# A change to a kernel

A Trainium2 kernel in raw Bass. Each change is traced through the code before it is run; then its result is given, and at the end why.

## The inputs

From the reference program:

~~~python
kernel_name = 'mk_xattn_ffn_d2_seqx_r8_2cc354'
~~~

The reference program's inputs, by name, type and shape:

~~~text
x: float32 [2, 512, 128]
ctx_1024: float32 [2, 77, 128]
L0_xattn_Wq: float32 [128, 128]
L0_xattn_bq: float32 [128]
L0_xattn_Wk: float32 [128, 128]
L0_xattn_bk: float32 [128]
L0_xattn_Wv: float32 [128, 128]
L0_xattn_bv: float32 [128]
L0_xattn_scale: float32 [1, 1, 128]
L0_ffn_Wr: float32 [8, 128]
L0_ffn_W1: float32 [8, 512, 128]
L0_ffn_W2: float32 [8, 128, 256]
L1_xattn_Wq: float32 [128, 128]
L1_xattn_Wkv: float32 [128, 256]
L1_ffn_W1: float32 [512, 128]
L1_ffn_b1: float32 [512]
L1_ffn_W2: float32 [128, 512]
L1_ffn_b2: float32 [128]
~~~

## The kernel

This version passes the check below. Parts that the changes do not touch are left out, as marked.

~~~python
import concourse.bass as bass
from concourse import mybir
from contextlib import ExitStack
import numpy as np
P = 128
B, N_TOK, C = 2, 512, 128
CTX = 77
HEADS = 16
HEAD_DIM = C // HEADS
EXPERTS, FFN = 8, 256
TILES = N_TOK // P
CHUNKS_PER_EXPERT = FFN // P
CHUNKS = EXPERTS * CHUNKS_PER_EXPERT
FF1 = 4 * C
# ... lines 15 to 20 stand in the diff
PACK = {}
_at = 0
for _name, _width in (("ctxT", B * CTX), ("Wkv0", 2 * C), ("Wq0", C), ("scale_bq", 2), ("ident", C),
                      ("Wkv1", 2 * C), ("Wq1T", C), ("WrT", EXPERTS), ("b1", FF1_CHUNKS), ("b2", 1),
                      ("kv_mask", KV_COLS), ("iota", EXPERTS)):
    PACK[_name] = (_at, _at + _width)
    _at += _width
PACK_COLS = _at
ROW_COLS = 2 * 2 * C + C
def build(nc, x, pack, rows, w1, w2, ternary_w, out):
# ... lines 31 to 33 left out
    with ctx:
        def sb(name, shape, dt=f32):
            return ctx.enter_context(nc.sbuf_tensor(name, shape, dt))
        def sem(name):
            return ctx.enter_context(nc.semaphore(name))
        def bank(name):
            return ctx.enter_context(nc.psum_tensor(name, [P, 512], f32))
        def per_half(name, shape, dt=f32):
            return [sb(f"{name}_{h}", shape, dt) for h in range(B)]
        small = sb("small", [P, PACK_COLS])
        row_sb = sb("row_sb", [1, ROW_COLS])
        w1_raw = sb("w1_raw", [P, RAW, 2 * FFN])
        w2_raw = sb("w2_raw", [P, RAW, CHUNKS_PER_EXPERT, C])
        tw_raw = sb("tw_raw", [P, 2, FF1])
        x_in = per_half("x_in", [P, TILES, C])
        def packed(name):
            a, b = PACK[name]
            return small[:, a:b]
        ctxT, ident = packed("ctxT"), packed("ident")
        w1_hi = sb("w1_hi", [P, EXPERTS, 2 * FFN], f32r)
        w1_lo = sb("w1_lo", [P, EXPERTS, 2 * FFN], f32r)
# ... lines 55 to 59 left out
        ones = sb("ones", [P, P])
# ... lines 61 to 96 left out
        xn1T = per_half("xn1T", [P, N_TOK])
        q_relu = [sb("q_relu", [P, N_TOK])] * B
        q_act = [sb("q_act", [P, N_TOK])] * B
        q_sq = per_half("q_sq", [P, N_TOK])
        q_cube = per_half("q_cube", [P, N_TOK])
        q_six = per_half("q_six", [P, N_TOK])
        q_rec = per_half("q_rec", [P, TILES])
        q_ratio = per_half("q_ratio", [P, TILES])
        q_inv = per_half("q_inv", [P, TILES])
# ... lines 106 to 113 stand in the diff
        top8_at = per_half("top8_at", [P, TILES, 8], u32)
        gap = per_half("gap", [P, TILES])
        gap_tanh = per_half("gap_tanh", [P, TILES])
        top_w = per_half("top_w", [P, 2, TILES])
        pick = per_half("pick", [P, 2, TILES, EXPERTS])
        pick_w = per_half("pick_w", [P, 2, TILES, EXPERTS])
        route = per_half("route", [P, TILES, EXPERTS])
        route_hl = per_half("route_hl", [P, TILES, 2 * EXPERTS], f32r)
        routeT = per_half("routeT", [2 * EXPERTS, N_TOK], f32r)
        moeT = [sb("moeT", [P, N_TOK])] * B
        x2 = per_half("x2", [P, TILES, C])
        xn3T = [sb("xn3T", [P, N_TOK])] * B
        s_max = per_half("s_max", [P, TILES])
        s_shift = [sb("s_shift", [P, TILES, CTX])] * B
        s_exp = per_half("s_exp", [P, TILES, CTX])
        s_sum = per_half("s_sum", [P, TILES])
        s_inv = per_half("s_inv", [P, TILES])
        probsT = [sb("probsT", [CTX, N_TOK])] * B
        x3 = x1
        xn4_hi = per_half("xn4_hi", [P, N_TOK], f32r)
        xn4_lo = per_half("xn4_lo", [P, N_TOK], f32r)
        yT = q_six
        SG, SW, AB, HL = 3, 3, 3, 4
        silu_g = [sb(f"silu_g_{i}", [P, N_TOK]) for i in range(SG)]
        gated = [sb(f"gated_{i}", [P, N_TOK]) for i in range(SW)]
        hid = [sb(f"hid_{i}", [P, N_TOK]) for i in range(AB)]
        hid_hi = [sb(f"hid_hi_{i}", [P, N_TOK], f32r) for i in range(HL)]
        hid_lo = [sb(f"hid_lo_{i}", [P, N_TOK], f32r) for i in range(HL)]
        route_b = [sb(f"route_b_{i}", [P, N_TOK]) for i in range(2)]
        gelu = [q_relu[0], q_act[0], q_sq[0], q_sq[1]]
        gelu_hi, gelu_lo = hid_hi, hid_lo
        gate_ps = [bank("gate_ps_0"), bank("gate_ps_1")]
        val_ps = [bank("val_ps_0"), bank("val_ps_1")]
        acc_ps = bank("acc_ps")
# ... lines 148 to 153 stand in the diff
        small_in, rows_in, tw_in = sem("small_in"), sem("rows_in"), sem("tw_in")
        x_loaded = [sem(f"x_loaded_{h}") for h in range(B)]
        w1_in = [sem(f"w1_in_{e}") for e in range(EXPERTS)]
        w2_in = [sem(f"w2_in_{e}") for e in range(EXPERTS)]
        ones_set, powers_set, v_ones_set = sem("ones_set"), sem("powers_set"), sem("v_ones_set")
        scale_row_ps, scale_read = sem("scale_row_ps"), sem("scale_read")
        sp_ln_ready, sp_ready = sem("sp_ln_ready"), sem("sp_ready")
        kv_ps_ready, kv_read = sem("kv_ps_ready"), sem("kv_read")
        k_div_ready, k_sq_ready, k_cube_ready, k_six_ready = (
            sem("k_div_ready"), sem("k_sq_ready"), sem("k_cube_ready"), sem("k_six_ready"))
        k_ratio_ready, k_factor_ready, k_feat_ready = (
            sem("k_ratio_ready"), sem("k_factor_ready"), sem("k_feat_ready"))
        kvh_ps_ready, kvh_ready = sem("kvh_ps_ready"), sem("kvh_ready")
        k1T_ps_ready, k1T_ready = sem("k1T_ps_ready"), sem("k1T_ready")
        wqk_ps_ready, wqk_ready = sem("wqk_ps_ready"), sem("wqk_ready")
        v1_ps_ready, v1_ready = sem("v1_ps_ready"), sem("v1_ready")
        abs_ready, abs_ps_ready, tern_ready, select_ready = (
            sem("abs_ready"), sem("abs_ps_ready"), sem("tern_ready"), sem("select_ready"))
        w_hi_ready, w_lo_ready = sem("w_hi_ready"), sem("w_lo_ready")
        var_ready, rstd_ready, ln_ready, lnT_ps_ready = (
            [sem(f"{name}_{i}") for i in LN] for name in ("var_ready", "rstd_ready", "ln_ready", "lnT_ps_ready"))
        xn1T_ready, q_ps_ready, q_relu_ready, q_act_ready = (
            sem("xn1T_ready"), sem("q_ps_ready"), sem("q_relu_ready"), sem("q_act_ready"))
        q_sq_ready, q_cube_ready, q_six_ready = (
# ... lines 178 to 184 stand in the diff
            sem("route_ready"), sem("routeT_ps_ready"), sem("routeT_ready"))
        spread_ready, route_b_ready = sem("spread_ready"), sem("route_b_ready")
        gate_ready, val_ready = sem("gate_ready"), sem("val_ready")
        silu_ready, gated_ready, hid_ready = sem("silu_ready"), sem("gated_ready"), sem("hid_ready")
        hid_hi_ready, hid_lo_ready, w2_done = sem("hid_hi_ready"), sem("hid_lo_ready"), sem("w2_done")
        acc_ready, moeT_ready, moe_ps_ready, x2_ready = (
            sem("acc_ready"), sem("moeT_ready"), sem("moe_ps_ready"), sem("x2_ready"))
        xn3T_ready, score_ps_ready, s_shift_ready, s_exp_ready = (
            sem("xn3T_ready"), sem("score_ps_ready"), sem("s_shift_ready"), sem("s_exp_ready"))
        probsT_ps_ready, probsT_ready = sem("probsT_ps_ready"), sem("probsT_ready")
        att1_ps_ready, x3_ready = sem("att1_ps_ready"), sem("x3_ready")
        xn4_hi_ready, xn4_lo_ready = sem("xn4_hi_ready"), sem("xn4_lo_ready")
        ff_ps_ready, gelu_ready, gelu_hi_ready, gelu_lo_ready = (
            sem("ff_ps_ready"), sem("gelu_ready"), sem("gelu_hi_ready"), sem("gelu_lo_ready"))
        y_ps_ready, y_ready, y_stored = sem("y_ps_ready"), sem("y_ready"), sem("y_stored")
        dve_chain, act_chain, pool_chain = sem("dve_chain"), sem("act_chain"), sem("pool_chain")
        def ln_index(layer, h, which):
            return 4 * layer + 2 * h + which
        block = ctx.enter_context(nc.Block())
        @block.sync
        def _(sp_q):
            sp_q.dma_start(x_in[0][:, :, :], x[0].rearrange("(p t) c -> p t c", t=TILES)).then_inc(x_loaded[0], 16)
            sp_q.dma_start(row_sb[:, :], rows).then_inc(rows_in, 16)
            sp_q.dma_start(small[:, :], pack).then_inc(small_in, 16)
            sp_q.dma_start(x_in[1][:, :, :], x[1].rearrange("(p t) c -> p t c", t=TILES)).then_inc(x_loaded[1], 16)
            for e in range(EXPERTS):
# ... lines 211 to 216 left out
            for h in range(B):
                sp_q.wait_ge(y_ready, h + 1)
                sp_q.dma_start(out[:, h, :], yT[h][:, :]).then_inc(y_stored, 16)
            sp_q.wait_ge(y_stored, 16 * B)
        @block.gpsimd
        def _(pool):
            nc.gpsimd.memset(ones[:, :], 1.0).then_inc(ones_set, 1)
# ... lines 224 to 233 left out
                nc.gpsimd.tensor_tensor(k_factor[:, :], k_ratio[:, :], half_power[0:CTX, 0:B],
                                        ALU.pow).then_inc(k_factor_ready, 1)
            def q_root(h):
# ... lines 237 to 246 stand in the diff
                pool.wait_ge(gated_ready, n + 1)
                pool.wait_ge(route_b_ready, n // CHUNKS_PER_EXPERT + 1)
                if n >= AB:
                    pool.wait_ge(hid_lo_ready, n - AB + 1)
                nc.gpsimd.tensor_tensor(hid[n % AB][:, :], gated[n % SW][:, :],
                                        route_b[(n // CHUNKS_PER_EXPERT) % 2][:, :],
                                        ALU.mult).then_inc(hid_ready, 1)
            def ff_round(h, c):
                k = FF1_CHUNKS * h + c
                pool.wait_ge(gelu_ready, k + 1)
                if h:
                    pool.wait_ge(y_ps_ready, h)
                else:
# ... lines 260 to 281 stand in the diff
            for c in range(FF1_CHUNKS):
                ff_round(0, c)
            rstd(ln_index(1, 1, 1))
            for c in range(FF1_CHUNKS):
                ff_round(1, c)
        @block.scalar
        def _(act):
            def w_hi(e):
                act.wait_ge(w1_in[e], 16)
                nc.scalar.activation(w1_hi[:, e, :], w1_raw[:, e % RAW, :], ACT.Copy).then_inc(w_hi_ready, 1)
                act.wait_ge(w2_in[e], 16)
                nc.scalar.activation(w2_hi[:, e, :, :], w2_raw[:, e % RAW, :, :], ACT.Copy).then_inc(w_hi_ready, 1)
            def softplus():
                act.wait_ge(scale_row_ps, 1)
                nc.scalar.activation(sp_in[:, 0:C], gate_ps[1][:, 0:C], ACT.Copy).then_inc(act_chain, 1)
                act.wait_ge(small_in, 16)
                a, _b = PACK["scale_bq"]
                nc.scalar.activation(sp_in[:, C:C + 1], small[:, a:a + 1], ACT.Copy).then_inc(scale_read, 1)
# ... lines 300 to 305 left out
                nc.scalar.activation(sp_ln[:, :], sp_exp[:, :], ACT.Ln, bias=1.0).then_inc(sp_ln_ready, 1)
            def k_squares(src, dst, ready, row, done):
                act.wait_ge(ready, 1)
                for b in range(B):
                    nc.scalar.activation(dst[:, b, :], src[:, b, :], ACT.Square,
                                         accum_out=k_sums[:, row, b:b + 1]).then_inc(done, 1)
            def ctx1_reads():
                act.wait_ge(k1T_ps_ready, 1)
                nc.scalar.activation(k1T[:, :], val_ps[0][:, 0:B * CTX], ACT.Copy).then_inc(k1T_ready, 1)
                act.wait_ge(v1_ps_ready, 1)
                nc.scalar.activation(v1[:, :, :], val_ps[1][0:CTX, 0:B * C].rearrange("p (b c) -> p b c", b=B),
                                     ACT.Copy).then_inc(v1_ready, 1)
            def wqk_read():
                act.wait_ge(wqk_ps_ready, 1)
                nc.scalar.activation(wq_k1T[:, :], val_ps[0][:, 0:B * CTX], ACT.Copy).then_inc(wqk_ready, 1)
# ... lines 321 to 327 left out
            def copy_T(dst, src, i, done):
                act.wait_ge(lnT_ps_ready[i], 1)
                nc.scalar.activation(dst[:, :], src[:, :], ACT.Copy).then_inc(done, 1)
            def q_first(h):
                act.wait_ge(q_ps_ready, h + 1)
                act.wait_ge(sp_ready, 1)
                nc.scalar.activation(q_relu[h][:, :], q_ps[h][:, :], ACT.Relu, bias=bq_inv_sp[:, :],
                                     scale=inv_sp[:, C:C + 1]).then_inc(q_relu_ready, 1)
            def q_square(h):
                act.wait_ge(q_act_ready, h + 1)
                nc.scalar.activation(q_sq[h][:, :], q_act[h][:, :], ACT.Square).then_inc(q_sq_ready, 1)
# ... lines 339 to 344 stand in the diff
            def silu(n):
                act.wait_ge(gate_ready, n + 1)
                if n >= SG:
                    act.wait_ge(gated_ready, n - SG + 1)
                nc.scalar.activation(silu_g[n % SG][:, :], gate_ps[n % 2][:, :], ACT.Silu).then_inc(silu_ready, 1)
            def read_spread(g):
                act.wait_ge(spread_ready, g + 1)
                if g >= 2:
                    act.wait_ge(hid_ready, CHUNKS_PER_EXPERT * (g - 1))
                nc.scalar.activation(route_b[g % 2][:, :], spread_ps[:, :], ACT.Copy).then_inc(route_b_ready, 1)
            def hid_round(n):
# ... lines 356 to 358 left out
                nc.scalar.activation(hid_hi[n % HL][:, :], hid[n % AB][:, :], ACT.Copy).then_inc(hid_hi_ready, 1)
            def read_acc(h):
                act.wait_ge(acc_ready, h + 1)
                nc.scalar.activation(moeT[h][:, :], acc_ps[:, :], ACT.Copy).then_inc(moeT_ready, 1)
            def softmax_exp(h):
                act.wait_ge(s_shift_ready, h + 1)
                nc.scalar.activation(s_exp[h][:, :, :], s_shift[h][:, :, :], ACT.Exp,
                                     scale=float(1.0 / np.sqrt(C))).then_inc(s_exp_ready, 1)
            def read_probsT(h):
                act.wait_ge(probsT_ps_ready, h + 1)
                nc.scalar.activation(probsT[h][:, :], side1[0:CTX, :], ACT.Copy).then_inc(probsT_ready, 1)
            def ff_gelu(h, c):
                k = FF1_CHUNKS * h + c
                act.wait_ge(ff_ps_ready, k + 1)
                if h:
                    act.wait_ge(gelu_lo_ready, k - FF1_CHUNKS + 1)
                a, _b = PACK["b1"]
                nc.scalar.activation(gelu[c][:, :], ff_ps[c][:, :], ACT.Gelu,
                                     bias=small[:, a + c:a + c + 1]).then_inc(gelu_ready, 1)
# ... lines 378 to 431 stand in the diff
            softmax_exp(1)
            for c in range(FF1_CHUNKS):
                ff_gelu(0, c)
            read_probsT(1)
            finish(0)
            copy_T(xn4_hi[1], acc_ps, ln_index(1, 1, 1), xn4_hi_ready)
            for c in range(FF1_CHUNKS):
# ... lines 439 to 441 left out
        def _(dve):
# ... lines 443 to 447 left out
            def ln_begin(src, i):
                for t in range(TILES):
                    last = nc.vector.bn_stats(ln_stats[i][:, t, :], src[:, t, :])
                link(last)
                for t in range(TILES):
                    last = nc.vector.bn_aggr(ln_mv[i][:, t, :], ln_stats[i][:, t, :])
                link(last)
                nc.vector.tensor_scalar(ln_var[i][:, :], ln_mv[i][:, :, 1], LN_EPS, None, ALU.add).then_inc(var_ready[i], 1)
            def ln_end(src, i):
                dve.wait_ge(rstd_ready[i], 1)
                for t in range(TILES):
                    nc.vector.tensor_scalar(ln_out[i][:, t, :], src[:, t, :], ln_mv[i][:, t, 0:1],
                                            ln_rstd[i][:, t:t + 1], ALU.subtract, ALU.mult).then_inc(ln_ready[i], 1)
            def softplus_end():
# ... lines 462 to 467 left out
                nc.vector.tensor_tensor(bq_inv_sp[:, :], inv_sp[:, C:C + 1], small[:, a + 1:b], ALU.mult).then_inc(sp_ready, 1)
# ... lines 469 to 494 left out
            def select_round():
                nc.vector.tensor_tensor(select[:, :, :],
                                        ident[0:2 * EXPERTS, 0:EXPERTS].unsqueeze(2).broadcast_to([2 * EXPERTS, EXPERTS, P]),
                                        ident[0:2 * EXPERTS, EXPERTS:2 * EXPERTS].unsqueeze(2).broadcast_to([2 * EXPERTS, EXPERTS, P]),
# ... lines 499 to 505 left out
            def att0_begin(h):
                dve.wait_ge(att0_ps_ready, h + 1)
                link(nc.vector.reciprocal(q_rec[h][:, :], side0[:, 0:TILES]))
                nc.vector.tensor_tensor(q_ratio[h][:, :], side0[:, TILES:2 * TILES], q_rec[h][:, :],
                                        ALU.mult).then_inc(q_ratio_ready, 1)
            def att0_end(h):
                dve.wait_ge(q_inv_ready, h + 1)
                link(nc.vector.tensor_scalar(q_inv_eps[h][:, :], q_inv[h][:, :], FOCUS_EPS, None, ALU.mult))
                for i, ps in enumerate((side0[:, P:P + 2 * KV_COLS], side1[:, 0:2 * KV_COLS])):
                    nd = ps.rearrange("p (t c) -> p t c", t=2)
# ... lines 516 to 520 left out
                for i, ps in enumerate((side0[:, P:P + 2 * KV_COLS], side1[:, 0:2 * KV_COLS])):
                    nd = ps.rearrange("p (t c) -> p t c", t=2)[:, :, 0:C]
                    last = nc.vector.tensor_tensor(
                        att0[h][:, 2 * i:2 * i + 2, :].rearrange("p t (g d) -> p t g d", g=HEADS),
                        nd.rearrange("p t (g d) -> p t g d", g=HEADS),
                        inv_den[h][:, 2 * i:2 * i + 2, :].unsqueeze(3).broadcast_to([P, 2, HEADS, HEAD_DIM]),
                        ALU.mult)
                last.then_inc(att0_read, 1)
# ... lines 529 to 536 stand in the diff
                lg = side1[:, 0:TILES * EXPERTS].rearrange("p (t e) -> p t e", t=TILES)
                for t in range(TILES):
                    last = nc.vector.max(top8[h][:, t, :], lg[:, t, :])
# ... lines 540 to 544 left out
            def route_weights(h):
# ... lines 546 to 549 left out
                for k in range(2):
                    last = nc.vector.tensor_tensor(pick[h][:, k, :, :],
                                                   packed("iota").unsqueeze(1).broadcast_to([P, TILES, EXPERTS]),
                                                   top8_at[h][:, :, k:k + 1].broadcast_to([P, TILES, EXPERTS]),
                                                   ALU.is_equal)
                link(last)
                for k in range(2):
                    last = nc.vector.tensor_tensor(pick_w[h][:, k, :, :], pick[h][:, k, :, :],
                                                   top_w[h][:, k, :].unsqueeze(2).broadcast_to([P, TILES, EXPERTS]),
# ... lines 559 to 561 left out
                link(nc.vector.tensor_copy(route_hl[h][:, :, 0:EXPERTS], route[h][:, :, :]))
                nc.vector.tensor_tensor(route_hl[h][:, :, EXPERTS:2 * EXPERTS], route[h][:, :, :],
                                        route_hl[h][:, :, 0:EXPERTS].bitcast(f32), ALU.subtract).then_inc(route_ready, 1)
            def route_T(h):
                dve.wait_ge(routeT_ps_ready, h + 1)
                nc.vector.tensor_copy(routeT[h][:, :], side1[0:2 * EXPERTS, :]).then_inc(routeT_ready, 1)
            def hidden(n):
                dve.wait_ge(val_ready, n + 1)
# ... lines 570 to 572 left out
                nc.vector.tensor_tensor(gated[n % SW][:, :], val_ps[n % 2][:, :], silu_g[n % SG][:, :],
                                        ALU.mult).then_inc(gated_ready, 1)
# ... lines 575 to 591 left out
            def add_moe(h):
                dve.wait_ge(moe_ps_ready, h + 1)
                nc.vector.tensor_tensor(x2[h][:, :, :], layer1_ps[h][:, :].rearrange("p (t c) -> p t c", t=TILES),
                                        x1[h][:, :, :], ALU.add).then_inc(x2_ready, 1)
# ... lines 596 to 602 left out
            def softmax_sum(h):
                dve.wait_ge(s_exp_ready, h + 1)
                link(nc.vector.tensor_reduce(s_sum[h][:, :], s_exp[h][:, :, :], AX.X, ALU.add))
                link(nc.vector.reciprocal(s_inv[h][:, :], s_sum[h][:, :]))
            def add_att1(h):
                dve.wait_ge(att1_ps_ready, h + 1)
                for t in range(TILES):
                    nc.vector.scalar_tensor_tensor(out=x3[h][:, t, :], in0=layer1_ps[h][:, t * P:(t + 1) * P],
                                                   scalar=s_inv[h][:, t:t + 1], in1=x2[h][:, t, :],
                                                   op0=ALU.mult, op1=ALU.add).then_inc(x3_ready, 1)
                dve.wait_ge(x3_ready, TILES * (h + 1))
            def xn4_rest(h):
                dve.wait_ge(xn4_hi_ready, h + 1)
                nc.vector.tensor_tensor(xn4_lo[h][:, :], layer1_ps[h][:, :], xn4_hi[h][:, :].bitcast(f32),
                                        ALU.subtract).then_inc(xn4_lo_ready, 1)
            def ff_rest(h, c):
                k = FF1_CHUNKS * h + c
                dve.wait_ge(gelu_hi_ready, k + 1)
                nc.vector.tensor_tensor(gelu_lo[c][:, :], gelu[c][:, :], gelu_hi[c][:, :].bitcast(f32),
                                        ALU.subtract).then_inc(gelu_lo_ready, 1)
# ... lines 623 to 631 left out
            ln_begin(x_in[1], ln_index(0, 1, 0))
# ... lines 633 to 635 left out
            ln_end(x_in[1], ln_index(0, 1, 0))
# ... lines 637 to 641 left out
            ln_begin(x1[0], ln_index(0, 0, 1))
            select_round()
            ln_end(x1[0], ln_index(0, 0, 1))
            xn2_rest(0)
            for n in range(B * CHUNKS):
# ... lines 647 to 656 left out
                if n == 4:
                    att0_end(1)
                    ln_begin(x1[1], ln_index(0, 1, 1))
                if n == 5:
# ... lines 661 to 704 stand in the diff
                ff_rest(1, c)
        @block.tensor
        def _(pe):
            def ln_T(dst, i):
                for t in range(TILES):
# ... lines 710 to 715 stand in the diff
                nc.tensor.matmul(gate_ps[1][:, 0:C], ones[0:1, :], row_sb[:, 4 * C:5 * C],
                                 start=True, stop=True).then_inc(scale_row_ps, 1)
                nc.tensor.matmul(gate_ps[0][0:CTX, :], ones[0:1, 0:CTX], row_sb[:, 0:4 * C], start=True, stop=False)
            def ctx0_keys_values():
                a, b = PACK["Wkv0"]
                pe.wait_ge(small_in, 16)
                for i in range(B):
                    last = nc.tensor.matmul(gate_ps[0][0:CTX, i * 2 * C:(i + 1) * 2 * C], ctxT[:, i * CTX:(i + 1) * CTX],
                                            small[:, a:b], start=False, stop=(i == B - 1))
                last.then_inc(kv_ps_ready, 1)
            def ctx1_keys_values():
                a, _b = PACK["Wkv1"]
                nc.tensor.matmul(val_ps[0][:, 0:B * CTX], small[:, a:a + C], ctxT, start=True, stop=True).then_inc(k1T_ps_ready, 1)
                for i in range(B):
                    last = nc.tensor.matmul(val_ps[1][0:CTX, i * C:(i + 1) * C], ctxT[:, i * CTX:(i + 1) * CTX],
                                            small[:, a + C:a + 2 * C], start=True, stop=True)
                last.then_inc(v1_ps_ready, 1)
            def ctx1_wq_keys():
                pe.wait_ge(k1T_ready, 1)
                nc.tensor.matmul(val_ps[0][:, 0:B * CTX], packed("Wq1T"), k1T[:, :], start=True, stop=True).then_inc(wqk_ps_ready, 1)
            def head_sums():
# ... lines 737 to 739 left out
                for i in range(B):
                    last = nc.tensor.matmul(acc_ps[:, i * KV_COLS:(i + 1) * KV_COLS], k_feat[:, i, :], v_ones[:, i, :],
                                            start=True, stop=True)
                last.then_inc(kvh_ps_ready, 1)
            def q_project(h):
# ... lines 745 to 748 left out
                nc.tensor.matmul(q_ps[h][:, :], packed("Wq0"), xn1T[h][:, :], start=True, stop=True).then_inc(q_ps_ready, 1)
            def att0_products(h):
                pe.wait_ge(kvh_ready, 1)
# ... lines 752 to 758 stand in the diff
                for t in range(TILES):
                    ps = side0[:, P + t * KV_COLS:P + (t + 1) * KV_COLS] if t < 2 else side1[:, (t - 2) * KV_COLS:(t - 1) * KV_COLS]
                    nc.tensor.matmul(ps, q_cube[h][:, t * P:(t + 1) * P], kv_heads[:, h, :], start=True, stop=True)
                pe.wait_ge(q_sq_ready, h + 1)
                for t in range(TILES):
                    nc.tensor.matmul(side0[:, t:t + 1], q_sq[h][:, t * P:(t + 1) * P], ones[:, 0:1], start=True, stop=True)
                pe.wait_ge(q_six_ready, h + 1)
                for t in range(TILES):
                    last = nc.tensor.matmul(side0[:, TILES + t:TILES + t + 1], q_six[h][:, t * P:(t + 1) * P], ones[:, 0:1],
# ... lines 768 to 780 stand in the diff
                pe.wait_ge(logits_read, h + 1)
                for t in range(TILES):
                    last = nc.tensor.transpose(side1[0:2 * EXPERTS, t * P:(t + 1) * P],
                                               route_hl[h][:, t, :].bitcast(f32), ident)
                last.then_inc(routeT_ps_ready, 1)
            def spread(g):
                h, e = divmod(g, EXPERTS)
                pe.wait_ge(routeT_ready, h + 1)
                pe.wait_ge(select_ready, 1)
# ... lines 790 to 801 stand in the diff
                pe.wait_ge(xn2_hi_ready, h + 1)
                if h == 0:
                    pe.wait_ge(w_lo_ready, 2 * e + 2)
                if n == 0:
                    pe.wait_ge(kv_read, 1)
                    pe.wait_ge(wqk_ready, 1)
                if n == 1:
                    pe.wait_ge(q_relu_ready, 2)
# ... lines 810 to 819 stand in the diff
                if m == 0:
                    pe.wait_ge(kvh_ready, 1)
                if j == 0 and h:
                    pe.wait_ge(moeT_ready, h)
                pe.wait_ge(hid_lo_ready, m + 1)
                hi, lo = hid_hi[m % HL][:, :], hid_lo[m % HL][:, :]
                nc.tensor.matmul(acc_ps[:, :], w2_lo[:, e, c, :], hi, start=(j == 0), stop=False)
                nc.tensor.matmul(acc_ps[:, :], w2_hi[:, e, c, :], lo, start=False, stop=False)
                nc.tensor.matmul(acc_ps[:, :], w2_hi[:, e, c, :], hi, start=False, stop=(j == CHUNKS - 1)).then_inc(w2_done, 1)
                if j == CHUNKS - 1:
                    pe.wait_ge(w2_done, m + 1)
# ... lines 831 to 837 stand in the diff
                if h == 0:
                    pe.wait_ge(tern_ready, 1)
                for t in range(TILES):
                    last = nc.tensor.transpose(layer1_ps[h][:, t * P:(t + 1) * P], moeT[h][:, t * P:(t + 1) * P], ident)
                last.then_inc(moe_ps_ready, 1)
            def scores(h):
                pe.wait_ge(xn3T_ready, h + 1)
                pe.wait_ge(x2_ready, h + 1)
                pe.wait_ge(wqk_ready, 1)
                for t in range(TILES):
                    last = nc.tensor.matmul(layer1_ps[h][:, t * CTX:(t + 1) * CTX], xn3T[h][:, t * P:(t + 1) * P],
                                            wq_k1T[:, h * CTX:(h + 1) * CTX], start=True, stop=True)
                last.then_inc(score_ps_ready, 1)
            def probs_turn(h):
                pe.wait_ge(s_exp_ready, h + 1)
                for t in range(TILES):
                    last = nc.tensor.transpose(side1[0:CTX, t * P:(t + 1) * P], s_exp[h][:, t, :], ident)
                last.then_inc(probsT_ps_ready, 1)
            def att1_products(h):
                pe.wait_ge(probsT_ready, h + 1)
                for t in range(TILES):
                    last = nc.tensor.matmul(layer1_ps[h][:, t * C:(t + 1) * C], probsT[h][:, t * P:(t + 1) * P], v1[:, h, :],
                                            start=True, stop=True)
                last.then_inc(att1_ps_ready, 1)
            def residual_T(h):
                pe.wait_ge(x3_ready, TILES * (h + 1))
# ... lines 864 to 872 stand in the diff
                pe.wait_ge(tern_ready, 2)
                if h == 0:
                    pe.wait_ge(silu_ready, B * CHUNKS)
                    if c >= 2:
                        pe.wait_ge(gated_ready, B * CHUNKS)
                else:
                    pe.wait_ge(gelu_ready, c + 1)
                w = tern[:, 0, c * P:(c + 1) * P]
                nc.tensor.matmul(ff_ps[c][:, :], w, xn4_lo[h][:, :], start=True, stop=False)
                nc.tensor.matmul(ff_ps[c][:, :], w, xn4_hi[h][:, :], start=False, stop=True).then_inc(ff_ps_ready, 1)
# ... lines 883 to 905 stand in the diff
                    router(0)
                if n == 1:
                    route_turn(0)
                    spread(0)
                if n % CHUNKS_PER_EXPERT == 1 and n + 1 < B * CHUNKS:
                    spread(n // CHUNKS_PER_EXPERT + 1)
                if n >= W2_LAG:
                    chunk_down(n - W2_LAG)
                if n == 2:
                    att0_products(1)
# ... lines 916 to 926 stand in the diff
                if n == 23:
                    pe.wait_ge(routeT_ready, 2)
# ... lines 929 to 951 stand in the diff
                ff_up(1, c)
            for c in range(FF1_CHUNKS):
                ff_down(1, c)
def kernel(x, ctx_1024, L0_xattn_Wq, L0_xattn_bq, L0_xattn_Wk, L0_xattn_bk, L0_xattn_Wv, L0_xattn_bv,
# ... lines 956 to 966 left out
    iota = np.tile(np.arange(EXPERTS, dtype=f), (P, 1))
    parts = {
        "ctxT": ctx_.reshape(B * CTX, C).T, "Wkv0": np.concatenate([wk0, wv0], 1), "Wq0": wq0,
        "scale_bq": np.stack([scale.reshape(C), bq], 1), "ident": np.eye(C, dtype=f), "Wkv1": wkv1, "Wq1T": wq1.T,
        "WrT": wr.T, "b1": b1.reshape(FF1_CHUNKS, P).T, "b2": b2.reshape(C, 1), "kv_mask": kv_mask, "iota": iota,
    }
    arrays = {
# ... lines 974 to 977 left out
        "w2": np.ascontiguousarray(w2.reshape(EXPERTS, C, CHUNKS_PER_EXPERT, P).transpose(3, 0, 2, 1)),
        "ternary_w": np.ascontiguousarray(np.stack([tw1.T, tw2.reshape(C, FF1_CHUNKS, P).transpose(2, 1, 0).reshape(P, FF1)], 1)),
# ... lines 980 to 987 left out
~~~

## The check

Each version is built for the chip and then run in the instruction-level simulator with its race detector on. The run must end, and the outputs must be finite and agree with the reference within bounds. A version can fail by a data race, a semaphore race, a deadlock, NaN or inf, wrong values, a read of memory that it has not written, or a refusal by the build. The simulator fills memory that was never written with NaN and refuses most reads of bytes that still belong to an earlier tile.

## Change 1, to the kernel above

~~~diff
--- before.py
+++ after.py
@@ -15,6 +15,7 @@
 FF1_CHUNKS = FF1 // P
 KV_COLS = C + HEADS
 W2_LAG = 3
+WARM = [12, 8, 8, 20, 4]
 RAW = 4
 FOCUS_EPS = 1e-6
 LN_EPS = 1e-5
@@ -106,8 +107,9 @@
         q_inv_eps = per_half("q_inv_eps", [P, TILES])
         den = per_half("den", [P, TILES, HEADS])
         inv_den = per_half("inv_den", [P, TILES, HEADS])
-        x1 = per_half("x1", [P, TILES, C])
-        att0 = x1
+        att0 = [sb("att0", [P, TILES, C])] * B
+        x1 = x_in
+        xn2T = sb("xn2T", [P, N_TOK])
         xn2_hi = per_half("xn2_hi", [P, N_TOK], f32r)
         xn2_lo = per_half("xn2_lo", [P, N_TOK], f32r)
         top8 = per_half("top8", [P, TILES, 8])
@@ -148,6 +150,7 @@
         spread_ps = bank("spread_ps")
         side0 = bank("side0")
         side1 = bank("side1")
+        y_ps = [spread_ps, side0]
         layer1_ps = [side0, acc_ps]
         q_ps = [side1, gate_ps[1]]
         ff_ps = [gate_ps[0], gate_ps[1], val_ps[0], val_ps[1]]
@@ -178,7 +181,7 @@
             sem("q_sq_ready"), sem("q_cube_ready"), sem("q_six_ready"))
         att0_ps_ready, q_ratio_ready, q_inv_ready, att0_read = (
             sem("att0_ps_ready"), sem("q_ratio_ready"), sem("q_inv_ready"), sem("att0_read"))
-        xn2_hi_ready, xn2_lo_ready = sem("xn2_hi_ready"), sem("xn2_lo_ready")
+        xn2_hi_ready, xn2T_ready, xn2_lo_ready = sem("xn2_hi_ready"), sem("xn2T_ready"), sem("xn2_lo_ready")
         logits_ready, logits_read, gap_ready, gap_tanh_ready = (
             sem("logits_ready"), sem("logits_read"), sem("gap_ready"), sem("gap_tanh_ready"))
         route_ready, routeT_ps_ready, routeT_ready = (
@@ -237,10 +240,12 @@
                 pool.wait_ge(q_ratio_ready, h + 1)
                 nc.gpsimd.tensor_tensor(q_inv[h][:, :], q_ratio[h][:, :], half_power[:, 0:TILES],
                                         ALU.pow).then_inc(q_inv_ready, 1)
-            def w_lo(e):
-                pool.wait_ge(w_hi_ready, 2 * e + 2)
+            def w1_rest(e):
+                pool.wait_ge(w_hi_ready, 2 * e + 1)
                 nc.gpsimd.tensor_tensor(w1_lo[:, e, :], w1_raw[:, e % RAW, :], w1_hi[:, e, :].bitcast(f32),
                                         ALU.subtract).then_inc(w_lo_ready, 1)
+            def w2_rest(e):
+                pool.wait_ge(w_hi_ready, 2 * e + 2)
                 nc.gpsimd.tensor_tensor(w2_lo[:, e, :, :], w2_raw[:, e % RAW, :, :], w2_hi[:, e, :, :].bitcast(f32),
                                         ALU.subtract).then_inc(w_lo_ready, 1)
             def weigh(n):
@@ -260,22 +265,29 @@
                     pool.wait_ge(w2_done, B * CHUNKS - HL + c + 1)
                 nc.gpsimd.tensor_scalar(gelu_hi[c][:, :], gelu[c][:, :], 1.0, 0.0, ALU.mult, ALU.add).then_inc(gelu_hi_ready, 1)
             rstd(ln_index(0, 0, 0))
+            for e in range(2):
+                w1_rest(e)
+                w2_rest(e)
             k_root()
             rstd(ln_index(0, 1, 0))
-            w_lo(0)
+            for e in range(2, 4):
+                w1_rest(e)
+                w2_rest(e)
             q_root(0)
-            w_lo(1)
+            for e in range(4, 6):
+                w1_rest(e)
+                w2_rest(e)
             rstd(ln_index(0, 0, 1))
-            w_lo(2)
+            for e in range(6, 8):
+                w1_rest(e)
+                w2_rest(e)
             for n in range(B * CHUNKS):
                 weigh(n)
-                if n % 2 == 0 and n < 10:
-                    w_lo(3 + n // 2)
                 if n == 1:
                     q_root(1)
                 if n == 4:
                     rstd(ln_index(0, 1, 1))
-                if n == 20:
+                if n == 21:
                     rstd(ln_index(1, 0, 0))
             rstd(ln_index(1, 0, 1))
             rstd(ln_index(1, 1, 0))
@@ -339,6 +351,12 @@
             def q_sixth(h):
                 act.wait_ge(q_cube_ready, h + 1)
                 nc.scalar.activation(q_six[h][:, :], q_cube[h][:, :], ACT.Square).then_inc(q_six_ready, 1)
+            def xn2_columns(h):
+                copy_T(xn2_hi[h], side0, ln_index(0, h, 1), xn2_hi_ready)
+                if h:
+                    act.wait_ge(xn2_lo_ready, h)
+                    act.wait_ge(logits_ready, h)
+                nc.scalar.activation(xn2T[:, :], side0[:, :], ACT.Copy).then_inc(xn2T_ready, 1)
             def route_tanh(h):
                 act.wait_ge(gap_ready, h + 1)
                 nc.scalar.activation(gap_tanh[h][:, :], gap[h][:, :], ACT.Tanh, scale=0.5).then_inc(gap_tanh_ready, 1)
@@ -378,54 +396,54 @@
             def finish(h):
                 act.wait_ge(y_ps_ready, h + 1)
                 a, b = PACK["b2"]
-                nc.scalar.activation(yT[h][:, :], spread_ps[:, :], ACT.Identity, bias=small[:, a:b]).then_inc(y_ready, 1)
+                nc.scalar.activation(yT[h][:, :], y_ps[h][:, :], ACT.Identity, bias=small[:, a:b]).then_inc(y_ready, 1)
             nc.scalar.preload_act_table_set("natural_log_exp_and_others")
             softplus()
+            w_hi(0)
             copy_T(xn1T[0], side0, ln_index(0, 0, 0), xn1T_ready)
+            w_hi(1)
             k_squares(k_div, k_sq, k_div_ready, 0, k_sq_ready)
             q_first(0)
             q_square(0)
             k_squares(k_cube, k_six, k_cube_ready, 1, k_six_ready)
-            w_hi(0)
+            w_hi(2)
             q_sixth(0)
             copy_T(xn1T[1], spread_ps, ln_index(0, 1, 0), xn1T_ready)
             ctx1_reads()
-            w_hi(1)
-            w_hi(2)
+            w_hi(3)
             q_first(1)
             q_square(1)
+            w_hi(4)
             q_sixth(1)
             wqk_read()
-            copy_T(xn2_hi[0], side0, ln_index(0, 0, 1), xn2_hi_ready)
+            w_hi(5)
+            w_hi(6)
+            xn2_columns(0)
+            w_hi(7)
             for n in range(B * CHUNKS):
                 silu(n)
                 if n == 0:
                     route_tanh(0)
-                    w_hi(3)
                 if n % CHUNKS_PER_EXPERT == 0 and n:
                     read_spread(n // CHUNKS_PER_EXPERT)
                 if n == 1:
                     read_spread(0)
-                if n in (2, 4, 6, 8):
-                    w_hi(3 + n // 2)
                 if n >= 2:
                     hid_round(n - 2)
                 if n == 7:
-                    copy_T(xn2_hi[1], side0, ln_index(0, 1, 1), xn2_hi_ready)
-                if n == 9:
+                    xn2_columns(1)
+                if n == 11:
                     route_tanh(1)
-                if n == 11:
+                if n == 12:
                     abs_sums()
                 if n == 19:
                     read_acc(0)
                 if n == 24:
                     copy_T(xn3T[0], side1, ln_index(1, 0, 0), xn3T_ready)
-                if n == 27:
-                    softmax_exp(0)
-                if n == 29:
-                    read_probsT(0)
             hid_round(B * CHUNKS - 2)
+            softmax_exp(0)
             hid_round(B * CHUNKS - 1)
+            read_probsT(0)
             read_acc(1)
             copy_T(xn4_hi[0], side0, ln_index(1, 0, 1), xn4_hi_ready)
             copy_T(xn3T[1], side1, ln_index(1, 1, 0), xn3T_ready)
@@ -529,8 +547,8 @@
                 dve.wait_ge(att0_read, h + 1)
                 link(nc.vector.tensor_tensor(x1[h][:, :, :], x_in[h][:, :, :], att0[h][:, :, :], ALU.add))
             def xn2_rest(h):
-                dve.wait_ge(xn2_hi_ready, h + 1)
-                nc.vector.tensor_tensor(xn2_lo[h][:, :], side0[:, :], xn2_hi[h][:, :].bitcast(f32),
+                dve.wait_ge(xn2T_ready, h + 1)
+                nc.vector.tensor_tensor(xn2_lo[h][:, :], xn2T[:, :], xn2_hi[h][:, :].bitcast(f32),
                                         ALU.subtract).then_inc(xn2_lo_ready, 1)
             def route_top(h):
                 dve.wait_ge(logits_ready, h + 1)
@@ -661,44 +679,42 @@
                     ln_end(x1[1], ln_index(0, 1, 1))
                 if n == 8:
                     xn2_rest(1)
-                if n == 9:
+                if n == 10:
                     route_top(1)
-                if n == 10:
+                if n == 11:
                     route_weights(1)
-                if n == 12:
+                if n == 13:
                     route_T(1)
-                if n == 13:
+                if n == 14:
                     thresholds()
                     ternary(0)
-                if n == 14:
+                if n == 15:
                     ternary(1)
                 if n == 20:
                     add_moe(0)
                     ln_begin(x2[0], ln_index(1, 0, 0))
-                if n == 21:
+                if n == 22:
                     ln_end(x2[0], ln_index(1, 0, 0))
                 if n == 26:
                     softmax_shift(0)
-                if n == 28:
-                    softmax_sum(0)
-                if n == 31:
-                    add_att1(0)
-                    ln_begin(x3[0], ln_index(1, 0, 1))
             hidden_rest(B * CHUNKS - 2)
             hidden_rest(B * CHUNKS - 1)
-            ln_end(x3[0], ln_index(1, 0, 1))
+            softmax_sum(0)
+            add_att1(0)
+            ln_begin(x3[0], ln_index(1, 0, 1))
             add_moe(1)
             ln_begin(x2[1], ln_index(1, 1, 0))
+            ln_end(x3[0], ln_index(1, 0, 1))
+            ln_end(x2[1], ln_index(1, 1, 0))
             xn4_rest(0)
-            ln_end(x2[1], ln_index(1, 1, 0))
             softmax_shift(1)
+            softmax_sum(1)
             for c in range(2):
-                ff_rest(0, c)
-            softmax_sum(1)
-            for c in range(2, FF1_CHUNKS):
                 ff_rest(0, c)
             add_att1(1)
             ln_begin(x3[1], ln_index(1, 1, 1))
+            for c in range(2, FF1_CHUNKS):
+                ff_rest(0, c)
             ln_end(x3[1], ln_index(1, 1, 1))
             xn4_rest(1)
             for c in range(FF1_CHUNKS):
@@ -710,6 +726,9 @@
                     pe.wait_ge(ln_ready[i], t + 1)
                     last = nc.tensor.transpose(dst[:, t * P:(t + 1) * P], ln_out[i][:, t, :], ident)
                 last.then_inc(lnT_ps_ready[i], 1)
+            def keep_warm(passes):
+                for _ in range(passes):
+                    nc.tensor.matmul(val_ps[1][:, 256:384], ones[:, :], ones[:, :], start=True, stop=True)
             def bias_rows():
                 pe.wait_ge(ones_set, 1)
                 pe.wait_ge(rows_in, 16)
@@ -752,7 +771,7 @@
                 pe.wait_ge(q_cube_ready, h + 1)
                 if h:
                     pe.wait_ge(routeT_ready, h)
-                    pe.wait_ge(xn2_lo_ready, h)
+                    pe.wait_ge(xn2T_ready, h)
                 else:
                     pe.wait_ge(q_relu_ready, 1)
                     pe.wait_ge(xn1T_ready, 1)
@@ -768,13 +787,11 @@
                                             start=True, stop=True)
                 last.then_inc(att0_ps_ready, 1)
             def router(h):
-                pe.wait_ge(xn2_lo_ready, h + 1)
+                pe.wait_ge(xn2T_ready, h + 1)
                 pe.wait_ge(att0_read, h + 1)
                 for t in range(TILES):
-                    for part in (xn2_lo, xn2_hi):
-                        last = nc.tensor.matmul(side1[:, t * EXPERTS:(t + 1) * EXPERTS],
-                                                part[h][:, t * P:(t + 1) * P].bitcast(f32), packed("WrT"),
-                                                start=(part is xn2_lo), stop=(part is xn2_hi))
+                    last = nc.tensor.matmul(side1[:, t * EXPERTS:(t + 1) * EXPERTS], xn2T[:, t * P:(t + 1) * P],
+                                            packed("WrT"), start=True, stop=True)
                 last.then_inc(logits_ready, 1)
             def route_turn(h):
                 pe.wait_ge(route_ready, h + 1)
@@ -790,12 +807,17 @@
                 if g:
                     pe.wait_ge(route_b_ready, g)
                 nc.tensor.matmul(spread_ps[:, :], select[:, e, :], routeT[h][:, :], start=True, stop=True).then_inc(spread_ready, 1)
-            def up(ps, h, e, col, done):
-                hi, lo = w1_hi[:, e, col:col + P], w1_lo[:, e, col:col + P]
-                nc.tensor.matmul(ps, lo, xn2_hi[h][:, :], start=True, stop=False)
-                nc.tensor.matmul(ps, hi, xn2_hi[h][:, :], start=False, stop=False)
-                pe.wait_ge(xn2_lo_ready, h + 1)
-                nc.tensor.matmul(ps, hi, xn2_lo[h][:, :], start=False, stop=True).then_inc(done, 1)
+            def up(n, h, e):
+                c = n % CHUNKS_PER_EXPERT
+                gate, val = gate_ps[n % 2][:, :], val_ps[n % 2][:, :]
+                for ps, col, done in ((gate, FFN + c * P, gate_ready), (val, c * P, val_ready)):
+                    hi, lo = w1_hi[:, e, col:col + P], w1_lo[:, e, col:col + P]
+                    if ps is val and n >= 2:
+                        pe.wait_ge(gated_ready, n - 1)
+                    nc.tensor.matmul(ps, lo, xn2_hi[h][:, :], start=True, stop=False)
+                    nc.tensor.matmul(ps, hi, xn2_hi[h][:, :], start=False, stop=False)
+                    pe.wait_ge(xn2_lo_ready, h + 1)
+                    nc.tensor.matmul(ps, hi, xn2_lo[h][:, :], start=False, stop=True).then_inc(done, 1)
             def chunk_up(n):
                 h, j = divmod(n, CHUNKS)
                 e, c = divmod(j, CHUNKS_PER_EXPERT)
@@ -810,10 +832,7 @@
                     pe.wait_ge(v1_ready, 1)
                 if n >= 2:
                     pe.wait_ge(silu_ready, n - 1)
-                up(gate_ps[n % 2][:, :], h, e, FFN + c * P, gate_ready)
-                if n >= 2:
-                    pe.wait_ge(gated_ready, n - 1)
-                up(val_ps[n % 2][:, :], h, e, c * P, val_ready)
+                up(n, h, e)
             def chunk_down(m):
                 h, j = divmod(m, CHUNKS)
                 e, c = divmod(j, CHUNKS_PER_EXPERT)
@@ -831,7 +850,7 @@
                     pe.sem_inc(acc_ready, 1)
             def ternary_sum():
                 pe.wait_ge(abs_ready, 2)
-                pe.wait_ge(xn2_lo_ready, B)
+                pe.wait_ge(xn2T_ready, B)
                 nc.tensor.matmul(side0[:, 0:2], ones[:, :], abs_sum[:, :], start=True, stop=True).then_inc(abs_ps_ready, 1)
             def moe_turn(h):
                 pe.wait_ge(moeT_ready, h + 1)
@@ -864,9 +883,9 @@
                 if h == 0:
                     pe.wait_ge(route_b_ready, B * EXPERTS)
                 else:
-                    pe.wait_ge(y_ready, h)
-                for t in range(TILES):
-                    nc.tensor.matmul(spread_ps[:, t * P:(t + 1) * P], x3[h][:, t, :], ident, start=(t == 0), stop=False,
+                    pe.wait_ge(xn4_lo_ready, h)
+                for t in range(TILES):
+                    nc.tensor.matmul(y_ps[h][:, t * P:(t + 1) * P], x3[h][:, t, :], ident, start=(t == 0), stop=False,
                                      skip_group_check=True)
             def ff_up(h, c):
                 pe.wait_ge(xn4_lo_ready, h + 1)
@@ -883,23 +902,29 @@
             def ff_down(h, c):
                 pe.wait_ge(gelu_lo_ready, FF1_CHUNKS * h + c + 1)
                 w = tern[:, 1, c * P:(c + 1) * P]
-                nc.tensor.matmul(spread_ps[:, :], w, gelu_lo[c][:, :], start=False, stop=False, skip_group_check=True)
-                last = nc.tensor.matmul(spread_ps[:, :], w, gelu_hi[c][:, :], start=False, stop=(c == FF1_CHUNKS - 1),
+                nc.tensor.matmul(y_ps[h][:, :], w, gelu_lo[c][:, :], start=False, stop=False, skip_group_check=True)
+                last = nc.tensor.matmul(y_ps[h][:, :], w, gelu_hi[c][:, :], start=False, stop=(c == FF1_CHUNKS - 1),
                                         skip_group_check=True)
                 if c == FF1_CHUNKS - 1:
                     last.then_inc(y_ps_ready, 1)
+            pe.wait_ge(ones_set, 1)
+            keep_warm(WARM[0])
             bias_rows()
             ctx0_keys_values()
             ln_T(side0, ln_index(0, 0, 0))
+            ctx1_keys_values()
             q_project(0)
-            ctx1_keys_values()
+            keep_warm(WARM[1])
             ln_T(spread_ps, ln_index(0, 1, 0))
             head_sums()
             q_project(1)
             ctx1_wq_keys()
+            keep_warm(WARM[2])
             att0_products(0)
+            keep_warm(WARM[3])
             pe.wait_ge(att0_read, 1)
             ln_T(side0, ln_index(0, 0, 1))
+            keep_warm(WARM[4])
             for n in range(B * CHUNKS):
                 chunk_up(n)
                 if n == 0:
@@ -916,11 +941,11 @@
                 if n == 6:
                     pe.wait_ge(att0_read, 2)
                     ln_T(side0, ln_index(0, 1, 1))
-                if n == 8:
+                if n == 9:
                     router(1)
-                if n == 11:
+                if n == 12:
                     route_turn(1)
-                if n == 12:
+                if n == 13:
                     ternary_sum()
                 if n == 19:
                     moe_turn(0)
@@ -929,23 +954,23 @@
                     ln_T(side1, ln_index(1, 0, 0))
                 if n == 25:
                     scores(0)
-                if n == 28:
-                    probs_turn(0)
-                if n == 30:
-                    att1_products(0)
-            for m in range(B * CHUNKS - W2_LAG, B * CHUNKS):
-                chunk_down(m)
+            chunk_down(B * CHUNKS - 3)
+            chunk_down(B * CHUNKS - 2)
+            probs_turn(0)
+            chunk_down(B * CHUNKS - 1)
+            att1_products(0)
             moe_turn(1)
             residual_T(0)
             ln_T(side0, ln_index(1, 0, 1))
+            pe.wait_ge(probsT_ready, 1)
+            ln_T(side1, ln_index(1, 1, 0))
+            scores(1)
             for c in range(FF1_CHUNKS):
                 ff_up(0, c)
-            ln_T(side1, ln_index(1, 1, 0))
-            scores(1)
             probs_turn(1)
+            att1_products(1)
             for c in range(FF1_CHUNKS):
                 ff_down(0, c)
-            att1_products(1)
             residual_T(1)
             ln_T(acc_ps, ln_index(1, 1, 1))
             for c in range(FF1_CHUNKS):
~~~

### Trace

1. The diff in order.
   - Adds `WARM`.
   - `att0` becomes one shared buffer, `x1` aliases `x_in`, and `xn2T` is new.
   - `y_ps = [spread_ps, side0]`; semaphore `xn2T_ready`.
   - Pool: `w_lo` splits into `w1_rest` and `w2_rest`, all run before the loop; `rstd(1,0,0)` moves to n=21.
   - ACT: `xn2_columns`, `finish` on `y_ps[h]`, early `w_hi`, `softmax_exp(0)` and `read_probsT(0)` after the loop.
   - DVE: `xn2_rest` reads `xn2T`; the n-slots shift and the tail is reordered.
   - PE: `keep_warm` on `val_ps[1][:, 256:384]`, router on `xn2T`, `up` merged, residual into `y_ps`, new prologue and tail order.

2. Space. The old `x1` was 2 × 2048 bytes per partition. The new `att0` is 2048 and `xn2T` is 2048. The net growth is zero.

3. Does the shared `att0` lose data? `att0_end(h)` writes it, `att0_read` is awaited, then `link(...tensor_tensor(x1[h], x_in[h], att0[h]...ADD))` reads it. `att0_end(1)` comes at n=4, behind that link. The in-place add uses one identical pattern, and `ln_end(x_in[1], ...)` precedes it on DVE with linked operations between. The later x1 readers expect the sum. It holds.

4. `xn2T` is written by ACT from `side0`. Its readers are DVE `xn2_rest` and PE `router`, both behind `xn2T_ready` at h+1. The overwrite for h=1 waits `xn2_lo_ready` 1 and `logits_ready` 1, which are exactly those two readers. DVE also reads `xn2_hi`, written one ACT instruction earlier; the Trainium skill calls ScalarE's queue strict FIFO, and `xn2T_ready` comes from the later one.

5. `side0` reuse. `att0_products(1)` now waits `xn2T_ready` 1. Both `side0` readers are ACT copies, and the second carries that increment. DVE no longer reads `side0` there. `ternary_sum` waits for 2. Dropping `xn2_lo_ready` there is sound. `up` still waits `xn2_lo_ready` before its third matmul and `gated_ready` n-1 before writing val. At n=2 that is 1, as before.

6. Prologue deadlock? ACT runs `w_hi(0)`, xn1T[0], `w_hi(1)`, the k squares, `w_hi(2)`, xn1T[1], the ctx1 reads, `w_hi(3)`, `w_hi(4)`, `wqk_read`, 5, 6, `xn2_columns(0)`, 7. Pool runs rstd, rests 0-1, `k_root`, `rstd(0,1,0)`, rests 2-3, `q_root(0)`, rests 4-5, `rstd(0,0,1)`, rests 6-7. Rest 1 needs `w_hi` 4, reached with no need of `k_root`. xn1T[1] needs `rstd(0,1,0)`, ahead of rest 2. Raw slot 0 for e=4 needs rest 0; slots 2 and 3 for e=6 and 7 need rests 2 and 3, all earlier. `xn2_columns(0)` needs `rstd(0,0,1)`, which needs `w_hi(5)`, issued before it. Rest 7 needs `w_hi(7)` and nothing circular. The DMA waits in the loop are left out; `w_lo_ready` still rises in the order w1, w2 per expert.

7. Middle trips. PE `router(1)` at n=9 needs ACT n=7. DVE `route_top(1)` at n=10 needs PE n=9. ACT tanh at 11 follows, and DVE weights at 11. PE `route_turn(1)` at 12, DVE `route_T(1)` at 13, and `spread(8)` at n=15 needs `routeT_ready` 2. ACT `abs_sums` at 12 feeds `ternary_sum` at 13, then `thresholds` at 14. Each consumer sits at or after its producer's trip. `rstd(1,0,0)` at Pool 21 follows DVE n=20 and precedes `ln_end` at DVE 22; `weigh(21)` needs gated 22, produced at DVE 21. No cycle.

8. Tail, first half. PE runs down 29, down 30, `probs_turn(0)`, down 31, `att1_products(0)`. ACT runs `hid_round(30)`, `softmax_exp(0)`, `hid_round(31)`, `read_probsT(0)`, `read_acc(1)`. `probs_turn(0)` needs the exp, which needs DVE n=26. `read_probsT(0)` needs the turn. Down 31 needs `hid_lo_ready` 32, from DVE `hidden_rest(31)`, which precedes `softmax_sum(0)`. It progresses.

9. Tail, second half. `ln_T(side1, (1,1,0))` waits `probsT_ready` 1, so `side1` is read out. Its `ln_end` precedes `xn4_rest(0)` on DVE. `scores(1)` needs `xn3T_ready` 2 and `x2_ready` 2. DVE `softmax_sum(1)` needs ACT `softmax_exp(1)`, ahead of the gelus. `add_att1(1)` needs `read_probsT(1)`, after four `ff_gelu(0, c)`, which need only `ff_up(0, c)` issued before `probs_turn(1)`. `ff_down(0, 2)` needs `ff_rest(0,2)` after `add_att1(1)`; `att1_products(1)` is issued first. No cycle.

10. `y_ps[1]` is `side0`. `residual_T(1)` waits `xn4_lo_ready` 1, and `xn4_rest(0)` is the last reader of `layer1_ps[0]`, after the ACT copy. Only the t=0 matmul has start, and the accumulation through `ff_down(1, 3)` sees no other start in that bank, since `ln_T(acc_ps, ...)` is elsewhere. `finish(0)` reads `spread_ps`, which nothing writes again.

11. `keep_warm` is legal: fp32 `ones`, 128 columns, after `ones_set`. Does it disturb v1? `ctx1_keys_values` fills `val_ps[1][0:CTX, 0:256]`; the warm columns are 256 to 383. Start clears bits, not data, and no group is open in that bank. Columns 256-383 are rewritten by `chunk_up(1)` with start before being read, behind `v1_ready`.

12. Bank sharing by time. `keep_warm(WARM[1])` finishes before `lnT_ps_ready` for xn1T[1], and the ACT v1 read comes after that. `keep_warm(WARM[2])` follows `ctx1_wq_keys`, which waits only `k1T_ready`, so the v1 read has no wait against it. The Trainium skill says a PE write and an ACT read of one bank and quadrant at the same time collide even at disjoint columns. This is a genuine exposure, and it depends on time.

13. How near is it? After the xn1T[1] copy, ACT does k1T (154 columns) and v1 (256 columns), together roughly 0.6 to 0.7 µs. PE has `q_project(1)` with 512 fp32 columns and then the 154-column fp32 product before the warm matmuls. The Trainium skill gives no fp32 pass count; even at bf16 speed these take some 0.3 µs, and fp32 would be slower. The wait lines of `q_project` are left out. The overlap is likely avoided in the expected schedule, though not proven.

14. Weighing. Values, waits and ordering close everywhere else. The riskiest access is the warm write in `val_ps[1]` beside the v1 read. Its bytes are disjoint by `[:, 256:384]`, and `pe.wait_ge(v1_ready, 1)` guards the real reuse. A pass is forecast, with a bank conflict as the main alternative.

Verdict before the run: it passes the check (chance of passing: 66 in 100).

### Result

The version failed with a data race.

~~~text
PsumBankConflict: PSUM bank conflict (core 0): PE WRITE(val_ps_1) and the earlier Activation READ(val_ps_1) both use PSUM bank 3, partitions 0-31, and nothing orders them: the earlier instruction is Activation instruction #22 and engine PE is only synchronized with Activation instructions through #21.
Prior Instruction I-338 : ACT Activation wait:S[v1_ps_ready]>=1 out=[dt.float32@v1_set:[[256, 77], [1, 256]]] in=[dt.float32@val_ps_1_set:[[512, 77], [1, 256]], 0, 1, 0] func=ActivationFunctionType.Copy  update:S[v1_ready]++1
Current Instruction I-1266 :  PE Matmult out=[dt.float32@val_ps_1_set+256:[[512, 128], [1, 128]]] in=[dt.float32@ones_set:[[128, 128], [1, 128]], dt.float32@ones_set:[[128, 128], [1, 128]]] start_tensor_calc=True stop_tensor_calc=True tile_size=(128, 128) tile_position=(0, 0) 
~~~

## Trying a fix

Step 12 found this: PE's `val_ps_1+256` write, I-1266, is the `WARM[2]` pass; Activation #22, I-338, is the v1 read, while PE is synchronized only through #21, `k1T`. A `v1_ready` wait before that pass covers `WARM[3]` and `WARM[4]` too.

~~~diff
--- before.py
+++ after.py
@@ -920,4 +920,5 @@
             q_project(1)
             ctx1_wq_keys()
+            pe.wait_ge(v1_ready, 1)
             keep_warm(WARM[2])
             att0_products(0)
~~~

The wait puts every later warm matmul after the v1 read. `WARM[1]` needs none: the v1 read follows the `xn1T[1]` copy, whose transposes PE issues after it. No cycle arises, because `ctx1_reads` needs only work PE issued before `ctx1_wq_keys`. The count is 1, from one increment. What remains is a second fault behind the first, in left-out waits or the reordered tail; the printed waits show none, so a pass is likely. Chance of passing: 86 in 100.

The patched version passed the check.

The run confirms that the single wait orders the pair; the patched version was not run on a chip. It cures the fault at its call site and keeps every warm pass. What it gives up is any overlap of the `WARM[2]` pass and the later PE work with the v1 read, and the bank allows none for the pass itself.

## Why change 1 failed

Step 12's rule decides the case: two engines have to be ordered per bank and 32-partition quadrant, not per byte. Before the change, the first PE write to `val_ps[1]` after the v1 read came in `chunk_up(1)`, behind `pe.wait_ge(v1_ready, 1)`.

On a chip an actual overlap raises `PSUM_COLLISION` and mostly gives the reader wrong data, so `v1` could be corrupt. Whether they overlap there is not run.

The trace in hindsight. Step 12 named the pair and the missing wait. Step 13 then discounted it: "The overlap is likely avoided in the expected schedule". The check asks for an order, and a duration supplies none.

The estimate did not support that either. It counted `q_project(1)` in full, though that comes before `pe.wait_ge(k1T_ready, 1)` and, as far as the printed lines show, can run beside the k1T copy. Once k1T is copied, ACT goes on to the v1 copy of 256 columns, if `v1_ps_ready` is already up. If `q_project(1)` is done by then, PE has one 154-column product before the warm matmuls. Overlap was therefore plausible.

Step 11 closed with "behind `v1_ready`", and step 14 repeated it. That wait guards `chunk_up(1)`, after every warm call. Steps 12 to 14 also left `WARM[3]` and `WARM[4]` out, so step 14's "Values, waits and ordering close everywhere else" was not shown. No printed wait on PE orders `WARM[3]` after the v1 read in the failing version. `WARM[4]` is ordered indirectly there: `pe.wait_ge(att0_read, 1)` needs `q_root(0)`, which Pool runs after the rests of expert 3, and those need `w_hi(3)`, which ACT runs after `ctx1_reads`. In the patched version the one wait stands before all three calls.

To carry over. When filler matmuls are added to a PSUM bank, list every ACT or DVE read or write of that bank and quadrant and find the wait that orders it against each filler call: before the filler, a PE wait that implies that access is complete, or before the access, a wait that implies the filler is complete, such as one on the filler itself or on a PE matmul after it. Disjoint columns, a wait on the preceding ACT instruction, or a time estimate does not order the pair.
